# A change to a kernel

A Trainium2 kernel in raw Bass. Each change is traced through the code before it is run; then its result is given, and at the end why.

## The inputs

From the reference program:

~~~python
kernel_name = 'mk_gnn_resnorm_d1_gnn_r16_65e711'
~~~

The reference program's inputs, by name, type and shape:

~~~text
x: float32 [3125, 128]
src: int32 [100000]
dst: int32 [100000]
L0_gnn_ln1_g: float32 [2, 128]
L0_gnn_ln1_b: float32 [2, 128]
L0_gnn_Wl: float32 [2, 128, 256]
L0_gnn_bl: float32 [2, 256]
L0_gnn_Wr: float32 [2, 128, 256]
L0_gnn_br: float32 [2, 256]
L0_gnn_att: float32 [2, 2, 128]
L0_gnn_gat_b: float32 [2, 256]
L0_gnn_proj_W: float32 [2, 256, 128]
L0_gnn_proj_b: float32 [2, 128]
L0_gnn_ln2_g: float32 [2, 128]
L0_gnn_ln2_b: float32 [2, 128]
L0_gnn_W1: float32 [2, 128, 512]
L0_gnn_b1: float32 [2, 512]
L0_gnn_W2: float32 [2, 512, 128]
L0_gnn_b2: float32 [2, 128]
~~~

## The kernel

This version passes the check below. Parts that the changes do not touch are left out, as marked.

~~~python
from contextlib import ExitStack
import concourse.bass as bass
from concourse import mybir
F32 = mybir.dt.float32
BF16 = mybir.dt.bfloat16
I32 = mybir.dt.int32
I16 = mybir.dt.int16
ALU = mybir.AluOpType
ACT = mybir.ActivationFunctionType
AX = mybir.AxisListType.X
P = 128
N, D, H, L, MLP, E = 3125, 128, 2, 2, 512, 100000
HD = H * D
EPS = 1e-5
SLOPE = 0.2
K = 2
UE = K * P
NU = -(-E // UE)
UJ = -(-NU // P)
ULAST = E - (NU - 1) * UE
W = 32
S = 16
HW = H * W
NB = -(-N // W)
NT = -(-N // P)
NP = NT * P
M = 2
ROWS = 18
TILE = 16
NO = -(-(NU + 1) // M)
RING = 16
RELS = 4
TJ = -(-E // (P * P))
EFULL = (TJ - 1) * P * P
ETILES = (E - EFULL) // P
EREST = E - EFULL - ETILES * P
RC = D + 2
PAD = 1 << 13
BIG = 2.0 ** 100
TOP = 2.0 ** 96
SLOTS = 32
TRASH = SLOTS
DRIFT = 32
REST_ROWS = N - (NT - 1) * P
PIECES = -(-P // REST_ROWS)
LAST_WIN = (N - 1) // S - 1
LOST_SLOT = (LAST_WIN + 1) % SLOTS
LOST = (LAST_WIN - SLOTS + 1) // 8 + 1
CUBE = 0.044715
ROOT = 0.7978845608028654
UT = 5
assert NT % UT == 0 and N * UE == 8 * E and RING * 8 == P and K == 2 and RING % M == 0
def gnn(nc, x, src, dst, ln1_g, ln1_b, Wl, bl, Wr, br, att, gat_b, proj_W, proj_b, ln2_g, ln2_b, W1, b1,
        W2, b2, out):
    tables = [nc.dram_tensor(f"table{i}", (NP + P, H * RC), F32, kind="Internal").ap() for i in range(L)]
    xr_splits = [nc.dram_tensor(f"xr_split{i}", (3 * (NP + P), HD), BF16, kind="Internal").ap() for i in range(L)]
    x_mid = nc.dram_tensor("x_mid", (NP + P, D), F32, kind="Internal").ap()
    rel_d = nc.dram_tensor("rel_d", (UJ * P * UE,), I16, kind="Internal").ap()
    with ExitStack() as ctx:
        def sb(name, shape, dt):
            return ctx.enter_context(nc.sbuf_tensor(name, shape, dt))
# ... lines 62 to 69 left out
        sel = sb("sel", [P, H, 3, W], F32)
# ... lines 71 to 98 left out
        acc = sb("acc", [P, SLOTS + 1, D + 1], F32)
        psum_z = [ctx.enter_context(nc.psum_tensor(f"psum{i}", [P, 512], F32)) for i in range(8)]
        sems = []
        def end_phase():
            nums = sorted(q.num for q in sems)
            runs = [i for i in range(len(nums)) if i == 0 or nums[i] != nums[i - 1] + 1] + [len(nums)]
            for i, j in zip(runs, runs[1:]):
                nc.gpsimd.dma_reset(range(nums[i], nums[j - 1] + 1))
                nc.gpsimd.sem_clear(range(nums[i], nums[j - 1] + 1))
            nc.all_engine_barrier()
            sems.clear()
        names = [0]
        def scratch(build, *args):
            names[0] += 1
            with ExitStack() as inner:
                def sbi(name, shape, dt):
                    return inner.enter_context(nc.sbuf_tensor(f"{name}_{names[0]}", shape, dt))
                with ExitStack() as si:
                    def semi(name):
                        sems.append(si.enter_context(nc.semaphore(f"{name}_{names[0]}")))
                        return sems[-1]
                    build(nc, sbi, semi, psum_z, *args)
                    end_phase()
# ... lines 122 to 150 left out
def setup(nc, sb, sem, ps, g):
# ... lines 152 to 185 left out
    last = sb("last", [P, NU], F32)
# ... lines 187 to 210 left out
    NFULL = N // P
    FU = NU // P
    LISTS = 16 * 8
    with nc.Block() as block:
# ... lines 215 to 242 left out
            def const(ins):
                n[0] += 1
                ins.then_inc(consts, 1)
                pool.wait_ge(consts, n[0])
# ... lines 247 to 275 left out
        CONSTS = 15 + K * H
        @block.vector
        def _(v):
            n = [0]
            def link(ins):
                n[0] += 1
                ins.then_inc(chain, 1)
                v.wait_ge(chain, n[0])
# ... lines 284 to 362 left out
            for j in range(2 * TJ):
                v.wait_ge(turned, j + 1)
                to = src_t[:, j, :] if j < TJ else dst_t[:, (j - TJ) * P:(j - TJ) * P + P]
                v.tensor_copy(to, ps[3 + j % 2][:, 0:P]).then_inc(copied, 1)
            v.wait_ge(copied, 2 * TJ)
# ... lines 368 to 373 left out
        def _(act):
            act.wait_ge(averaged, 1)
            def tick(k, at, turn):
                i = at(0)
                hold(act, squared, i)
                act.activation(ps[7][:, 0:D], tile(xs, i), ACT.Square, bias=g["neg_mean"][:, bass.ds(i, 1)],
                               accum_out=g["var"][:, bass.ds(i, 1)]).then_inc(squared, 1)
            tiles(act, tick, 0, 0)
            act.wait_ge(squared, NT)
        @block.tensor
        def _(pe):
# ... lines 385 to 394 left out
            for j in range(2 * TJ):
                if j >= 2:
                    pe.wait_ge(copied, j - 1)
                pe.transpose(ps[3 + j % 2][:, 0:P], src_f[:, j, :] if j < TJ else dst_df[:, j - TJ, :],
                             g["ident"][:, :]).then_inc(turned, 1)
def hold(eng, semaphore, value, gate=None):
    if isinstance(value, int) and value <= 0:
        return
    eng.wait_ge(semaphore, value)
    if gate is not None:
        eng.sem_inc(gate)
def tiles(eng, tick, lo, tail):
    for k in range(2 * UT):
        tick(k % UT, lambda c, k=k: k + c, k // UT)
    with eng.Fori(2, NT // UT) as g:
        r = {c: eng.snap(g * UT + c) for c in range(lo, UT + 1)}
        for k in range(UT):
            tick(k, lambda c, k=k: r[k + c], g)
    for k in range(tail):
        tick(k, lambda c, k=k: NT + k + c, NT // UT)
def has(i, lag):
    return not isinstance(i, int) or 0 <= i - lag < NT
def tile(ap, i):
    return ap[:, bass.ds(i, 1), :].rearrange("p a d -> p (a d)")
def row_bc(ap, n):
    return ap.unsqueeze(2).to_broadcast([ap.shape[0], ap.shape[1], n])
def load_weights(sp, w, given, layer, first, others):
    l1 = slice(layer, layer + 1)
    def column(i, name):
        return w["gcol"][:, i:i + 1], given[name][l1].rearrange("l f -> f l")
    for done, loads in (
        (first, [
# ... lines 427 to 449 left out
def project_nodes(nc, sb, sem, ps, wts, given, s):
# ... lines 451 to 479 left out
    FIRST, OTHERS = 16 * 8, 16 * (9 + 17)
    bank_t = [0, 1, 2, 0, 1]
    bank_p = [3, 4, 5, 3, 4]
    with nc.Block() as block:
        @block.sync
        def _(sp):
            load_weights(sp, w, given, 0, weights_in, others_in)
            load_weights(sp, wts[1], given, 1, others_in, others_in)
            def tick(k, at, turn):
                i = at(0)
                if has(i, 3):
                    hold(sp, row_ready, at(-2), gate)
                    sp.dma_start(s["tables"][0][bass.ds(at(-3) * P, P), :],
                                 row[:, (k - 3) % UT, :, :].rearrange("p h c -> p (h c)")
                                 ).then_inc(row_out[(k - 3) % UT], 16)
                if has(i, 5):
                    hold(sp, split_ready, at(-4), gate)
                    sp.dma_start(s["xr_splits"][0][bass.ds(at(-5) * (3 * P), 3 * P), :
                                               ].rearrange("(n q) c -> n (q c)", q=3),
                                 split[:, k, :, :].rearrange("p q c -> p (q c)")).then_inc(split_out[k], 16)
# ... lines 500 to 523 left out
        def _(v):
            n = [0]
            def link(ins):
                n[0] += 1
                ins.then_inc(chain, 1)
                v.wait_ge(chain, n[0])
# ... lines 530 to 533 left out
            def tick(k, at, turn):
                i = at(0)
                if has(i, 0):
                    hold(v, xn_turned, at(-4))
                    v.tensor_scalar(xn[:, k, :], tile(xs, i), neg_mean[:, bass.ds(i, 1)], rstd[:, bass.ds(i, 1)],
                                    ALU.add, ALU.mult).then_inc(xn_ready, 1)
                if has(i, 2):
                    kk = (k - 2) % UT
                    pp = ps[bank_p[kk]]
                    hold(v, proj_ready, at(-1))
                    hold(v, row_out[kk], (turn if k >= 2 else turn - 1) * 16)
                    v.tensor_tensor(row[:, kk, :, 0:D], pp[:, 0:HD].rearrange("p (h d) -> p h d", h=H),
                                    w["blr"][:, 0:HD].rearrange("p (h d) -> p h d", h=H), ALU.add
# ... lines 547 to 564 left out
        def _(act):
# ... lines 566 to 568 left out
            def tick(k, at, turn):
# ... lines 570 to 575 left out
                if has(i, 3):
                    kk = (k - 3) % UT
                    hold(act, proj_read, at(-2))
                    hold(act, split_out[kk], (turn if k >= 3 else turn - 1) * 16)
                    act.copy(split[:, kk, 0, :], xrf[:, kk, :]).then_inc(hi_ready, 1)
                if has(i, 4):
                    kk = (k - 4) % UT
                    hold(act, rest_ready, at(-3))
                    act.copy(split[:, kk, 1, :], rest[:, kk, :]).then_inc(mid_ready, 1)
            tiles(act, tick, -4, 4)
        @block.tensor
        def _(pe):
            pe.wait_ge(weights_in, FIRST)
            def tick(k, at, turn):
                i = at(0)
                if has(i, 0):
                    hold(pe, xn_ready, at(1))
                    hold(pe, h_ready, at(-1))
                    pe.transpose(ps[bank_t[k]][:, 0:P], xn[:, k, :], s["ident"][:, :]).then_inc(xn_turned, 1)
                if has(i, 1):
                    kk = (k - 1) % UT
                    hold(pe, h_ready, at(0))
                    hold(pe, proj_read, at(-2))
                    pe.matmul(ps[bank_p[kk]][:, :], hT[:, kk, :], w["wlr"][:, :], start=True, stop=True
                              ).then_inc(proj_ready, 1)
            tiles(pe, tick, -2, 1)
def begin_layer(nc, sb, sem, ps, s, layer):
    state = sem("state")
    moved = sem("moved")
    with nc.Block() as block:
        @block.gpsimd
        def _(pool):
            pool.memset(s["step"][:, :], 0.0).then_inc(state, 1)
            pool.memset(s["count"][:, :], 0.0).then_inc(state, 1)
            pool.tensor_copy(s["win_col"][:, :], s["win_col0"][:, :]).then_inc(state, 1)
            pool.tensor_copy(s["row_no"][:, :], s["row_no0"][:, :]).then_inc(state, 1)
            pool.tensor_copy(s["at_x"][:, :], s["at_x0"][:, :]).then_inc(state, 1)
            pool.tensor_copy(s["at_s"][:, :], s["at_s0"][:, :]).then_inc(state, 1)
            pool.tensor_copy(s["at_a"][:, :], s["at_a0"][:, :]).then_inc(state, 1)
            pool.wait_ge(state, 7)
        @block.vector
        def _(v):
            v.memset(s["fresh"][:, 0:1], TOP).then_inc(moved, 1)
            v.memset(s["acc"][:, 0, :], 0.0).then_inc(moved, 1)
            v.tensor_scalar(s["tab_x"][:, :], s["at_x0"][:, :], 3.0 * S, None, ALU.mult).then_inc(moved, 1)
            v.tensor_copy(s["tab_a"][:, :], s["at_a0"][:, :]).then_inc(moved, 1)
            v.tensor_copy(s["tab_s"][:, :], s["tab_s0"][:, :]).then_inc(moved, 1)
            v.wait_ge(state, 7)
            set_dests(v, s, layer, moved, make_dests(v, s, layer, moved, 5))
def make_dests(v, s, layer, moved, n):
    valid = s["valid"][:, :]
    v.tensor_scalar(valid, s["tile_no"][:, :], 8.0, 8.0, ALU.mult, ALU.add).then_inc(moved, 1)
    v.wait_ge(moved, n + 1)
    v.tensor_scalar(valid, valid, s["count"][:, :], s["gen"][0:1, :], ALU.is_equal, ALU.subtract).then_inc(moved, 1)
    v.wait_ge(moved, n + 2)
    v.tensor_scalar(valid, valid, 1.0, 1.0, ALU.add, ALU.min).then_inc(moved, 1)
    v.wait_ge(moved, n + 3)
    n += 3
    for q in range(PIECES if layer == L - 1 else 1):
        d = s["dest"][:, q, :]
        v.tensor_scalar(d, s["tile_no"][:, :], float(P), float(REST_ROWS * q - lost_row(layer)), ALU.mult, ALU.add
                        ).then_inc(moved, 1)
        v.wait_ge(moved, n + 1)
        v.tensor_tensor(d, d, valid, ALU.mult).then_inc(moved, 1)
        n += 2
    return n
def set_dests(v, s, layer, moved, n):
    v.wait_ge(moved, n)
    for q in range(PIECES if layer == L - 1 else 1):
        v.tensor_scalar(s["tab_d"][:, q, :], s["dest"][:, q, :], float(lost_row(layer)), None, ALU.add
                        ).then_inc(moved, 1)
        n += 1
    v.wait_ge(moved, n)
def lost_row(layer):
    return (NT - 1) * P if layer == L - 1 else NP
def of_step(w):
    return [u for u in range(w * M, w * M + M) if 0 <= u < NU]
def behind(w):
    return [u for u in range(w * M - 1, w * M + M - 1) if 0 <= u < NU]
def behind_of(u):
    return (u + 1) // M
def node_step(t):
    return min(behind_of(t * TILE + 20), NO - 1) + 8
def edge_pass(nc, sb, sem, ps, wts, s, layer):
    last = layer == L - 1
    w, wn = wts[layer], wts[min(layer + 1, L - 1)]
    rows_in = [sem(f"rows_in{i}") for i in range(ROWS)]
    xr_in = [sem(f"xr_in{i}") for i in range(4 * M)]
    rel_in = [sem(f"rel_in{i}") for i in range(RING // RELS)]
    oh_ready = sem("oh_ready")
    z_ready = sem("z_ready")
    lz_ready = sem("lz_ready")
    diff_ready = sem("diff_ready")
    base_ready = sem("base_ready")
    score_ready = sem("score_ready")
    held = sem("held")
    low_ready = sem("low_ready")
    low2_ready = sem("low2_ready")
    both_ready = sem("both_ready")
    run_ready = sem("run_ready")
    next_ready = sem("next_ready")
    max_ready = sem("max_ready")
    carried = sem("carried")
    ex_ready = sem("ex_ready")
    ex_turned = sem("ex_turned")
    wgt_ready = sem("wgt_ready")
    sums_ready = sem("sums_ready")
    added = sem("added")
    half_added = sem("half_added")
    cleared = sem("cleared")
    begun = sem("begun")
    moved = sem("moved")
    listed = sem("listed")
    xo_in = [sem(f"xo_in{i}") for i in range(2)]
    staged = sem("staged")
    comb_ready = sem("comb_ready")
    den_ready = sem("den_ready")
    inv_ready = sem("inv_ready")
    an_ready = sem("an_ready")
    an_turned = sem("an_turned")
    gt_ready = sem("gt_ready")
    proj_ready = sem("proj_ready")
# ... lines 698 to 713 left out
    down_ready = sem("down_ready")
    z2_ready = sem("z2_ready")
    x2_ready = sem("x2_ready")
    mean1_ready = sem("mean1_ready")
# ... lines 718 to 720 left out
    xn1_ready = sem("xn1_ready")
    if last:
        x0_in = [sem(f"x0_in{i}") for i in range(2)]
        xe_ready = sem("xe_ready")
        y_out = [sem(f"y_out{i}") for i in range(2)]
    else:
        x2_out = [sem(f"x2_out{i}") for i in range(2)]
        ones_set = sem("ones_set")
        xn1_turned = sem("xn1_turned")
        h1_ready = sem("h1_ready")
        next_proj = sem("next_proj")
        row_made = sem("row_made")
        xrf_ready = sem("xrf_ready")
        row_ready = sem("row_ready")
        hi_ready = sem("hi_ready")
        rest_ready = sem("rest_ready")
        mid_ready = sem("mid_ready")
        split_ready = sem("split_ready")
        row_out = [sem(f"row_out{i}") for i in range(2)]
        split_out = [sem(f"split_out{i}") for i in range(2)]
    rows = sb("rows", [P, ROWS, K, H, RC], F32)
    relb = sb("relb", [3 * W, RING, UE], I16)
    oh = sb("oh", [3 * W, 2 * M, UE], BF16)
    xrw = sb("xrw", [3 * W, 4 * M, HD], BF16)
    lz = sb("lz", [P, M, H * UE], F32)
    diff = sb("diff", [P, RING * K, HW], BF16)
    base = sb("base", [P, 2 * M, K * H, W], F32)
    hold_s = sb("hold_s", [P, 4 * M, P], F32)
    low = sb("low", [P, M], F32)
    low2 = sb("low2", [HW, M], F32)
    both = sb("both", [HW, M], F32)
    nxt = sb("nxt", [HW, M], F32)
    peak = sb("peak", [P, 4 * M], F32)
    ex = sb("ex", [P, 2 * M, P], F32)
    wgt = sb("wgt", [P, 2 * M, K * HW], F32)
    hop = sb("hop", [1, NU], F32)
    ci = sb("ci", [1, 1], I32)
    cf = sb("cf", [1, 1], F32)
    tf = sb("tf", [1, NT + 1], F32)
    nm, acc = s["nm"], s["acc"]
    def two(name, shape, dt=F32):
        return [sb(f"{name}{i}", [P] + shape, dt) for i in range(2)]
    xo = two("xo", [D])
    stg = sb("stg", [P, 9, D + 1], F32)
    rden = two("rden", [H, 1])
    an = two("an", [H, D])
    gT = two("gT", [H, P])
    y1 = sb("y1", [P, D], F32)
    x1 = two("x1", [D])
    sums = sb("sums", [P, 4], F32)
    mean = sb("mean", [P, 4], F32)
    var = sb("var", [P, 4], F32)
    std = sb("std", [P, 4], F32)
    rstd = sb("rstd", [P, 4], F32)
    junk1 = sb("junk1", [P, D], F32)
    junk2 = sb("junk2", [P, D], F32)
    xn2 = two("xn2", [D])
    h2 = two("h2", [P])
    am = two("am", [MLP])
    am2 = sb("am2", [P, MLP], F32)
    arg = two("arg", [MLP])
    ge = two("ge", [MLP // P, P])
    y2 = sb("y2", [P, D], F32)
    x2 = two("x2", [D])
    xn1 = two("xn1", [D])
    if last:
        x0 = two("x0", [D])
        xe = two("xe", [D])
    else:
        xe = x2
        h1 = two("h1", [P])
        row = two("row", [H, RC])
        dots = sb("dots", [P, H, D], F32)
        xrf = two("xrf", [HD])
        rest = two("rest", [HD])
        split = two("split", [3, HD], BF16)
    HALF = RING // 2
    STEPS = NO + 7
    END = node_step(NT - 1) + 19
    def scores(g):
        return ps[2 + g % 2]
    def bank(t):
        return ps[6 + t % 2] if t < NT - 1 else ps[0]
    def col2(t):
        return 0 if t % 2 == 0 else 2
    def col1(t):
        return 3 if t % 2 == 0 else 1
    def nodes(i, at):
        return [t for t in range(NT) if node_step(t) + at == i]
    def place(u):
        return u % (4 * M)
    with nc.Block() as block:
        @block.gpsimd
        def _(pool):
            for u in range(NU):
                if u >= 2 * M and u % M == 0:
                    pool.wait_ge(z_ready, u - M)
                for t in range(K):
                    c = u * K + t
                    pool.indirect_dma_start(rows[:, u % ROWS, t, :, :].rearrange("p h c -> p (h c)"), None,
                                            s["tables"][layer][0:NP, :],
                                            bass.IndirectOffsetOnAxis(ap=s["src_t"][:, c // P, c % P:c % P + 1], axis=0)
                                            ).then_inc(rows_in[u % ROWS], 16)
            for k in range(ROWS):
                pool.wait_ge(rows_in[k], len(range(k, NU, ROWS)) * 16 * K)
        @block.sync
        def _(sp):
            def rels(i):
                n = min(RELS, NU - i)
                c = i % RING // RELS
                hold(sp, z_ready, i + RELS - RING)
                sp.dma_start(relb[:, RELS * c:RELS * c + n, :].rearrange("p k e -> p (k e)"),
                             s["rel_d"][i * UE:(i + n) * UE].partition_broadcast(3 * W)).then_inc(rel_in[c], 16)
            def ranges(i):
                for u in of_step(i):
                    x = sp.value_load(s["tab_x"][0:1, u:u + 1], min_val=0, max_val=3 * S * (NP // S - 2))
                    hold(sp, z_ready, u - 4 * M + 1)
                    sp.dma_start(xrw[:, place(u), :], s["xr_splits"][layer][bass.ds(x, 3 * W), :]
                                 ).then_inc(xr_in[place(u)], 16)
            rels(0)
# ... lines 841 to 843 left out
            for i in range(END):
# ... lines 845 to 848 left out
                for t in nodes(i, -2):
                    hold(sp, x1_ready, t - 1)
                    n = N - t * P if t == NT - 1 and layer == 0 else P
                    old = s["x"] if layer == 0 else s["x_mid"]
                    sp.dma_start(xo[t % 2][0:n, :], old[t * P:t * P + n, :]).then_inc(xo_in[t % 2], 16)
                if last:
                    for t in nodes(i, 4):
                        hold(sp, xe_ready, t - 1)
                        n = N - t * P if t == NT - 1 else P
                        sp.dma_start(x0[t % 2][0:n, :], s["x"][t * P:t * P + n, :]).then_inc(x0_in[t % 2], 16)
                    for t in nodes(i, 13):
                        sp.wait_ge(xn1_ready, t + 1)
                        if t == NT - 1:
                            for c in range(2):
                                sp.wait_ge(y_out[c], 16 * PIECES * len(range(c, NT - 1, 2)))
                        for q in range(1 if t == NT - 1 else PIECES):
                            n = min(REST_ROWS, P - q * REST_ROWS)
                            to = sp.value_load(s["tab_d"][0:1, q, t:t + 1], min_val=0, max_val=N - n)
                            sp.dma_start(s["out"][bass.ds(to, n), :], xn1[t % 2][q * REST_ROWS:q * REST_ROWS + n, :]
                                         ).then_inc(y_out[t % 2], 16)
                else:
                    for t in nodes(i, 11):
                        to = sp.value_load(s["tab_d"][0:1, 0, t:t + 1], min_val=0, max_val=NP)
                        sp.wait_ge(x2_ready, t + 1)
                        sp.dma_start(s["x_mid"][bass.ds(to, P), :], x2[t % 2][:, :]).then_inc(x2_out[t % 2], 16)
                    for t in nodes(i, 16):
                        to = sp.value_load(s["tab_d"][0:1, 0, t:t + 1], min_val=0, max_val=NP)
                        sp.wait_ge(row_ready, t + 1)
                        sp.dma_start(s["tables"][layer + 1][bass.ds(to, P), :],
                                     row[t % 2][:, :, :].rearrange("p h c -> p (h c)")).then_inc(row_out[t % 2], 16)
                    for t in nodes(i, 18):
                        to = sp.value_load(s["tab_d"][0:1, 0, t:t + 1], min_val=0, max_val=NP)
                        sp.wait_ge(split_ready, t + 1)
                        sp.dma_start(s["xr_splits"][layer + 1][bass.ds(to * 3, 3 * P), :
                                                               ].rearrange("(n q) c -> n (q c)", q=3),
                                     split[t % 2][:, :, :].rearrange("p q c -> p (q c)")).then_inc(split_out[t % 2], 16)
# ... lines 885 to 889 left out
            for c in range(2):
                n = len(range(c, NT, 2))
                sp.wait_ge(xo_in[c], 16 * n)
                if last:
                    sp.wait_ge(x0_in[c], 16 * n)
                    sp.wait_ge(y_out[c], 16 * (PIECES * n - (PIECES - 1 if c == (NT - 1) % 2 else 0)))
                else:
                    sp.wait_ge(x2_out[c], 16 * n)
                    sp.wait_ge(row_out[c], 16 * n)
                    sp.wait_ge(split_out[c], 16 * n)
        @block.tensor
        def _(pe):
            def score(u):
                g = u // M
                out = scores(g)[:, u % M * P:u % M * P + P]
                pe.wait_ge(lz_ready, u + 1)
                if u % M == 0:
                    pe.wait_ge(base_ready, g + 1)
# ... lines 908 to 917 left out
                    m.then_inc(score_ready, 1)
            def project(u):
                z = ps[u % M]
                pe.wait_ge(rows_in[u % ROWS], (u // ROWS + 1) * (16 * K))
                pe.wait_ge(xr_in[place(u)], (u // (4 * M) + 1) * 16)
                pe.wait_ge(oh_ready, u // M + 1)
                hold(pe, lz_ready, u - M + 1)
                for h in range(H):
                    for t in range(K):
                        o = h * UE + t * P
                        pe.matmul(z[:, o:o + P], rows[:, u % ROWS, t, h, 0:D], s["ident"][:, :], is_transpose=True,
                                  start=(h == 0 and t == 0), stop=False, skip_group_check=True)
                for h in range(H):
                    m = pe.matmul(z[:, h * UE:h * UE + UE], xrw[:, place(u), h * D:h * D + D], oh[:, u % (2 * M), :],
                                  start=False, stop=(h == H - 1), skip_group_check=True)
                m.then_inc(z_ready, 1)
            def node_work(i):
                for t in nodes(i, 1):
                    pe.wait_ge(an_ready, t + 1)
                    for h in range(H):
                        m = pe.transpose(bank(t)[:, h * P:h * P + P], an[t % 2][:, h, :], s["ident"][:, :])
                    m.then_inc(an_turned, 1)
                for t in nodes(i, 2):
                    pe.wait_ge(gt_ready, t + 1)
                    for h in range(H):
                        m = pe.matmul(bank(t)[:, 0:D], gT[t % 2][:, h, :], w["pw"][:, h, :], start=(h == 0),
                                      stop=(h == H - 1))
                    m.then_inc(proj_ready, 1)
                for t in nodes(i, 6):
                    pe.wait_ge(h2_ready, t + 1)
                    for c in range(MLP // P):
                        m = pe.matmul(bank(t)[:, c * P:c * P + P], w["w1"][:, c * P:c * P + P], h2[t % 2][:, :],
                                      start=True, stop=True)
                    m.then_inc(up_ready, 1)
                for t in nodes(i, 14):
                    if not last:
                        pe.wait_ge(h1_ready, t + 1)
                        pe.matmul(bank(t)[:, :], h1[t % 2][:, :], wn["wlr"][:, :], start=True, stop=True
                                  ).then_inc(next_proj, 1)
                for t in nodes(i, 0):
                    pe.wait_ge(staged, t + 1)
                    if t < NT - 1:
                        hold(pe, z2_ready if last else xrf_ready, t - 1)
                    else:
                        pe.wait_ge(lz_ready, NU)
                    for h in range(H):
                        for c in range(3):
                            for m in range(P // W):
                                mm = pe.matmul(bank(t)[m * W:m * W + W, h * (D + 1):h * (D + 1) + D + 1],
                                               s["sel"][:, h, c, :], stg[:, 2 * m + c, :], start=(c == 0),
                                               stop=(c == 2), skip_group_check=True)
                    mm.then_inc(comb_ready, 1)
            for i in range(END):
                for t in nodes(i, 5):
                    pe.wait_ge(xn2_ready, t + 1)
                    pe.transpose(bank(t)[:, 0:P], xn2[t % 2][:, :], s["ident"][:, :]).then_inc(xn2_turned, 1)
                for t in nodes(i, 13):
                    if not last:
                        pe.wait_ge(xn1_ready, t + 1)
                        pe.transpose(bank(t)[:, 0:P], xn1[t % 2][:, :], s["ident"][:, :]).then_inc(xn1_turned, 1)
                for t in nodes(i, 9):
                    pe.wait_ge(gelu_ready, t + 1)
                    for c in range(MLP // P):
                        m = pe.matmul(bank(t)[:, 0:D], ge[t % 2][:, c, :], w["w2"][:, c, :], start=(c == 0),
                                      stop=(c == MLP // P - 1))
                    m.then_inc(down_ready, 1)
                old = behind(i - 6)
                if old:
                    pe.wait_ge(wgt_ready, i - 5)
                    hold(pe, added, i - 6)
                    for u in old:
                        c = (u + 1) % M * (D + 1)
                        for t in range(K):
                            for h in range(H):
                                o = t * HW + h * W
                                m = pe.matmul(ps[5][o:o + W, c:c + D + 1], wgt[:, (u + 1) % (2 * M), o:o + W],
                                              rows[:, u % ROWS, t, h, 0:D + 1], start=True, stop=True)
                    m.then_inc(sums_ready, 1)
                for j in range(M):
                    if (i - 1) * M + j in of_step(i - 1):
                        score((i - 1) * M + j)
                    if j == M - 1:
                        node_work(i)
                    if i * M + j in of_step(i):
                        project(i * M + j)
                    old = behind(i - 4)
                    if j == 0 and old:
                        pe.wait_ge(ex_ready, i - 3)
                        hold(pe, wgt_ready, i - 4)
                        for u in old:
                            c = (u + 1) % M * P
# ... lines 1009 to 1011 left out
        def _(act):
            def relu(u):
                act.wait_ge(z_ready, u + 1)
                hold(act, score_ready, u // M)
                act.activation(lz[:, u % M, :], ps[u % M][:, :], ACT.Relu).then_inc(lz_ready, 1)
            for i in range(END):
                new = of_step(i - 1)
# ... lines 1019 to 1021 left out
                if old:
# ... lines 1023 to 1025 left out
                    o = (old[0] + 1) % (2 * M)
                    act.copy(wgt[:, o:o + n, :].rearrange("p u c -> p (u c)"), ps[4][:, c * P:(c + n) * P]
                             ).then_inc(wgt_ready, 1)
                for u in new[1:]:
# ... lines 1030 to 1035 left out
                for t in nodes(i, 14):
                    if not last:
                        act.wait_ge(xn1_turned, t + 1)
                        hold(act, next_proj, t - 1)
# ... lines 1040 to 1056 left out
                    act.activation(std[:, c:c + 2], var[:, c:c + 2], ACT.Sqrt, bias=s["eps_t"][:, 0:1], scale=1.0 / D
                                   ).then_inc(std2_ready, 1)
                elif first:
                    c = col2(first[0])
                    act.activation(std[:, c:c + 1], var[:, c:c + 1], ACT.Sqrt, bias=s["eps_t"][:, 0:1], scale=1.0 / D
                                   ).then_inc(std2_ready, 1)
                elif second:
                    c = col1(second[0])
                    act.activation(std[:, c:c + 1], var[:, c:c + 1], ACT.Sqrt, bias=s["eps_t"][:, 0:1], scale=1.0 / D
                                   ).then_inc(std1_ready, 1)
                for t in nodes(i, 8):
                    act.wait_ge(arg_ready, t + 1)
                    act.activation(arg[t % 2][:, :], arg[t % 2][:, :], ACT.Tanh, scale=ROOT).then_inc(tanh_ready, 1)
                for t in nodes(i, 7):
                    act.wait_ge(up_ready, t + 1)
                    hold(act, gelu_ready, t - 1)
                    for c in range(MLP // P):
                        m = act.activation(am[t % 2][:, c * P:c * P + P], bank(t)[:, c * P:c * P + P], ACT.Identity,
                                           bias=w["b1_col"][:, c:c + 1])
                    m.then_inc(a_ready, 1)
                    act.wait_ge(a_ready, t + 1)
                    hold(act, arg_ready, t)
                    act.activation(am2[:, :], am[t % 2][:, :], ACT.Square).then_inc(sq_ready, 1)
                new = of_step(i - 2)
                if new:
                    o = place(new[0])
                    n = len(new)
                    act.wait_ge(score_ready, i - 1)
                    hold(act, ex_ready, i - 4)
                    act.copy(hold_s[:, o:o + n, :].rearrange("p u c -> p (u c)"), scores(i - 2)[:, 0:n * P]
                             ).then_inc(held, 1)
                old = behind(i - 3)
                for u in old:
                    act.wait_ge(max_ready, i - 2)
                    hold(act, ex_turned, i - 4)
                    m = act.activation(ex[:, (u + 1) % (2 * M), :], hold_s[:, place(u), :], ACT.Exp,
                                       bias=peak[:, place(u + 1):place(u + 1) + 1], scale=-1.0)
                if old:
                    m.then_inc(ex_ready, 1)
                for t in nodes(i, 0):
                    act.wait_ge(added, min(behind_of(t * TILE + 20), NO - 1) + 1)
                    hold(act, comb_ready, t)
                    o = act.value_load(s["tab_s"][0:1, t:t + 1], min_val=0, max_val=SLOTS - 8)
                    act.copy(stg[:, 0:8, :].rearrange("p a c -> p (a c)"),
                             acc[:, bass.ds(o, 8), :].rearrange("p a c -> p (a c)"))
                    o = act.value_load(s["tab_s"][0:1, t + 1:t + 2], min_val=0, max_val=SLOTS - 8)
                    act.copy(stg[:, 8, :], acc[:, bass.ds(o, 1), :].rearrange("p a c -> p (a c)")).then_inc(staged, 1)
                for t in nodes(i, 10):
                    act.wait_ge(mean1_ready, t + 1)
                    hold(act, var1_ready, t)
                    c = col1(t)
                    act.activation(junk1[:, :], xe[t % 2][:, :], ACT.Square, bias=mean[:, c:c + 1],
                                   accum_out=var[:, c:c + 1]).then_inc(var1_ready, 1)
                for t in nodes(i, 3):
                    act.wait_ge(mean2_ready, t + 1)
                    hold(act, var2_ready, t)
                    c = col2(t)
                    act.activation(junk2[:, :], x1[t % 2][:, :], ACT.Square, bias=mean[:, c:c + 1],
                                   accum_out=var[:, c:c + 1]).then_inc(var2_ready, 1)
                if not last:
                    for t in nodes(i, 15):
                        act.wait_ge(xrf_ready, t + 1)
                        hold(act, split_out[t % 2], t // 2 * 16)
                        act.copy(split[t % 2][:, 0, :], xrf[t % 2][:, :]).then_inc(hi_ready, 1)
                    for t in nodes(i, 16):
                        act.wait_ge(rest_ready, t + 1)
                        act.copy(split[t % 2][:, 1, :], rest[t % 2][:, :]).then_inc(mid_ready, 1)
        @block.vector
        def _(v):
            def one_hot(i):
                for u in of_step(i):
                    if u % RELS == 0 or u == of_step(i)[0]:
                        v.wait_ge(rel_in[u % RING // RELS], (u // RING + 1) * 16)
                    m = v.tensor_scalar(oh[:, u % (2 * M), :], relb[:, u % RING, :], s["win_col"][0:3 * W, 0:1], None,
                                        ALU.is_equal)
                m.then_inc(oh_ready, 1)
            def differ(c):
                o = c % 2 * HALF
                n = min(HALF, NU - c * HALF)
                v.tensor_tensor(diff[:, o * K:(o + n) * K, :],
                                s["row_no"][:, :].unsqueeze(1).to_broadcast([P, n * K, HW]),
                                row_bc(s["cyc_t"][:, c * HALF * K:(c * HALF + n) * K], HW), ALU.not_equal
                                ).then_inc(diff_ready, 1)
            def lowest(b):
                new = of_step(b)
                n, o = len(new), place(new[0])
                c = b % 8 * M + 1
                f = s["fresh"][0:HW, b * M:b * M + M] if b < NO - 1 else s["fresh"][0:HW, NU + 1 - M:NU + 1]
                v.wait_ge(held, b + 1)
                hold(v, both_ready, b)
                if n < M:
                    v.memset(low[:, n:M], TOP).then_inc(low_ready, 1)
                v.tensor_reduce(low[:, 0:n], hold_s[:, o:o + n, :], AX, ALU.min).then_inc(low_ready, 2 if n == M else 1)
                v.wait_ge(low_ready, 2 * b + 2)
                v.tensor_copy(low2[:, :], low[HW:P, :]).then_inc(low2_ready, 1)
                v.wait_ge(low2_ready, b + 1)
                v.tensor_tensor(both[:, :], low[0:HW, :], low2[:, :], ALU.min).then_inc(both_ready, 1)
                v.wait_ge(both_ready, b + 1)
                if c == 1:
                    v.wait_ge(carried, b // 8 + 1)
                v.tensor_tensor_scan(nm[:, c:c + M], f, both[:, :], nm[:, c - 1:c], ALU.max, ALU.min
                                     ).then_inc(run_ready, 1)
                v.wait_ge(run_ready, b + 1)
# ... lines 1160 to 1166 left out
                for t in range(K):
                    m = v.tensor_tensor(peak[t * HW:t * HW + HW, o:o + M], nxt[:, :], nm[:, c - 1:c - 1 + M], ALU.min)
                m.then_inc(max_ready, 1)
            def bases(i):
# ... lines 1171 to 1183 left out
            def next_pass():
                v.wait_ge(added, NO)
                v.scalar_tensor_tensor(hop[:, :], s["at_s"][:, :], float(TRASH), s["at_a"][:, :], ALU.add, ALU.subtract
                                       ).then_inc(moved, 1)
# ... lines 1188 to 1190 left out
                v.scalar_tensor_tensor(s["at_a"][:, :], hop[:, :], s["gen"][0:1, :], s["at_a"][:, :], ALU.mult, ALU.add
                                       ).then_inc(moved, 1)
                v.tensor_scalar(s["at_x"][:, :], s["at_x"][:, :], s["step"][0:1, :], float(NP // S - 2), ALU.add, ALU.min
                                ).then_inc(moved, 1)
                v.tensor_scalar(s["at_s"][:, :], s["at_s"][:, :], s["step"][0:1, :], None, ALU.add).then_inc(moved, 1)
# ... lines 1196 to 1220 left out
                v.tensor_scalar(tf[:, :], tf[:, :], s["step"][0:1, :], 0.5, ALU.mult, ALU.mult).then_inc(moved, 1)
                return make_dests(v, s, layer, moved, 19)
            v.tensor_copy(nm[:, 0:1], nm[:, (NU - 1) // M % 8 * M + (NU - 1) % M + 1:
                                         (NU - 1) // M % 8 * M + (NU - 1) % M + 2]).then_inc(carried, 1)
            b, halves = [0], [0]
            if not last:
                for i in range(2):
                    v.memset(row[i][:, :, D:D + 1], 1.0).then_inc(ones_set, 1)
            if layer == 0:
                v.memset(xo[(NT - 1) % 2][:, :], 0.0).then_inc(begun, 1)
            if last:
                v.memset(x0[(NT - 1) % 2][:, :], 0.0).then_inc(begun, 1)
            v.wait_ge(carried, 1)
# ... lines 1234 to 1236 left out
            for i in range(END):
                for u in behind(i - 7):
                    j = v.value_load(s["tab_a"][0:1, u:u + 1], min_val=0, max_val=TRASH)
                    v.wait_ge(sums_ready, i - 6)
                    hold(v, added, i - 7)
                    a = acc[:, bass.ds(j, 1), :].rearrange("p a c -> p (a c)")
                    c = (u + 1) % M * (D + 1)
                    m = v.scalar_tensor_tensor(a, a, s["keep"][:, u:u + 1], ps[5][:, c:c + D + 1], ALU.mult, ALU.add)
                    if u == behind(i - 7)[-1]:
                        m.then_inc(added, 1)
                    else:
                        halves[0] += 1
                        m.then_inc(half_added, 1)
                        v.wait_ge(half_added, halves[0])
                for t in nodes(i, 1):
                    c = bank(t)[:, 0:H * (D + 1)].rearrange("p (h c) -> p h c", h=H)
                    v.wait_ge(comb_ready, t + 1)
                    v.tensor_scalar(rden[t % 2][:, :, :], c[:, :, D:D + 1], 1e-16, None, ALU.add).then_inc(den_ready, 1)
                    v.wait_ge(den_ready, t + 1)
# ... lines 1256 to 1271 left out
                for t in nodes(i, 10):
                    c = col1(t)
                    v.wait_ge(down_ready, t + 1)
                    v.scalar_tensor_tensor(y2[:, :], bank(t)[:, 0:D], 0.5, w["b2_row"][:, :], ALU.mult, ALU.add
                                           ).then_inc(z2_ready, 1)
                    v.wait_ge(z2_ready, t + 1)
                    if last:
                        v.tensor_tensor(x2[t % 2][:, :], y2[:, :], x1[t % 2][:, :], ALU.add).then_inc(x2_ready, 1)
                        v.wait_ge(x2_ready, t + 1)
# ... lines 1281 to 1284 left out
                        v.wait_ge(xe_ready, t + 1)
                    else:
                        hold(v, x2_out[t % 2], t // 2 * 16)
                        hold(v, xn1_ready, t - 1)
# ... lines 1289 to 1292 left out
                for t in nodes(i, 15):
                    if not last:
                        v.wait_ge(next_proj, t + 1)
                        hold(v, row_out[t % 2], t // 2 * 16)
# ... lines 1297 to 1300 left out
                        v.tensor_tensor(xrf[t % 2][:, :], bank(t)[:, HD:2 * HD], wn["blr"][:, HD:2 * HD], ALU.add
                                        ).then_inc(xrf_ready, 1)
                        v.wait_ge(row_made, t + 1)
                        for h in range(H):
# ... lines 1305 to 1320 left out
                if first:
                    t = first[0]
                    c = col2(t)
                    n = 2 if second else 1
                    v.wait_ge(std2_ready, t + 1)
                    v.reciprocal(rstd[:, c:c + n], std[:, c:c + n]).then_inc(rstd2_ready, 1)
# ... lines 1327 to 1330 left out
                for t in second:
                    c = col1(t)
                    if not first:
# ... lines 1334 to 1336 left out
                        v.wait_ge(rstd1_ready, b[0])
                    if last:
                        hold(v, y_out[t % 2], t // 2 * (16 * PIECES))
                    else:
                        hold(v, xn1_turned, t - 1)
                    v.tensor_scalar(xn1[t % 2][:, :], xe[t % 2][:, :], mean[:, c:c + 1], rstd[:, c:c + 1], ALU.add,
# ... lines 1343 to 1349 left out
                for t in nodes(i, 8):
                    v.wait_ge(tanh_ready, t + 1)
                    hold(v, down_ready, t - 1)
                    v.scalar_tensor_tensor(ge[t % 2][:, :, :].rearrange("p c n -> p (c n)"), arg[t % 2][:, :], 1.0,
                                           am[t % 2][:, :], ALU.add, ALU.mult).then_inc(gelu_ready, 1)
                if not last:
                    for t in nodes(i, 16):
                        v.wait_ge(hi_ready, t + 1)
# ... lines 1358 to 1363 left out
                if i == node_step(LOST - 1) + 1:
                    a = acc[:, LOST_SLOT:LOST_SLOT + 2, :].rearrange("p a c -> p (a c)")
                    v.wait_ge(staged, LOST)
                    v.tensor_scalar(a, a, s["gen"][:, 0:1], None, ALU.mult).then_inc(cleared, 1)
                    v.wait_ge(cleared, 1)
                if i == STEPS + 1:
                    tables_moved = next_pass()
            v.wait_ge(listed, 1)
            v.wait_ge(staged, NT)
            v.tensor_tensor(s["tab_s"][:, :], tf[:, :], s["tab_s0"][:, :], ALU.add).then_inc(moved, 1)
            set_dests(v, s, layer, moved, tables_moved + 1)
_INS = ['x', 'src', 'dst', 'L0_gnn_ln1_g', 'L0_gnn_ln1_b', 'L0_gnn_Wl', 'L0_gnn_bl', 'L0_gnn_Wr', 'L0_gnn_br',
        'L0_gnn_att', 'L0_gnn_gat_b', 'L0_gnn_proj_W', 'L0_gnn_proj_b', 'L0_gnn_ln2_g', 'L0_gnn_ln2_b', 'L0_gnn_W1',
        'L0_gnn_b1', 'L0_gnn_W2', 'L0_gnn_b2']
_OUTS = [((N, D), 'float32')]
def kernel(**inputs):
# ... lines 1380 to 1385 left out
    for name in _INS:
        a = _np.ascontiguousarray(inputs[name])
        arrays[f"in_{name}_dram"] = a
        args.append(nc.dram_tensor(f"in_{name}_dram", a.shape, _mybir.dt.from_np(a.dtype), kind="ExternalInput").ap())
    for i, (shape, dtype) in enumerate(_OUTS):
        dt = _mybir.dt.from_np(_np.dtype(dtype))
        args.append(nc.dram_tensor(f"out_{i}_dram", shape, dt, kind="ExternalOutput").ap())
    gnn(nc, *args)
    r = _run(nc, [arrays], core_ids=[0])
    got = tuple(r.results[0][f"out_{i}_dram"] for i in range(len(_OUTS)))
    return got[0]
~~~

## The check

Each version is built for the chip and then run in the instruction-level simulator with its race detector on. The run must end, and the outputs must be finite and agree with the reference within bounds. A version can fail by a data race, a semaphore race, a deadlock, NaN or inf, wrong values, a read of memory that it has not written, or a refusal by the build. The simulator fills memory that was never written with NaN and refuses most reads of bytes that still belong to an earlier tile.

## Change 1, to the kernel above

~~~diff
--- before.py
+++ after.py
@@ -655,7 +655,7 @@
 def behind_of(u):
     return (u + 1) // M
 def node_step(t):
-    return min(behind_of(t * TILE + 20), NO - 1) + 8
+    return min(behind_of(t * TILE + 20), NO - 1) + 9
 def edge_pass(nc, sb, sem, ps, wts, s, layer):
     last = layer == L - 1
     w, wn = wts[layer], wts[min(layer + 1, L - 1)]
@@ -761,7 +761,7 @@
     def two(name, shape, dt=F32):
         return [sb(f"{name}{i}", [P] + shape, dt) for i in range(2)]
     xo = two("xo", [D])
-    stg = sb("stg", [P, 9, D + 1], F32)
+    stg = two("stg", [9, D + 1])
     rden = two("rden", [H, 1])
     an = two("an", [H, D])
     gT = two("gT", [H, P])
@@ -954,19 +954,20 @@
                         pe.wait_ge(h1_ready, t + 1)
                         pe.matmul(bank(t)[:, :], h1[t % 2][:, :], wn["wlr"][:, :], start=True, stop=True
                                   ).then_inc(next_proj, 1)
-                for t in nodes(i, 0):
-                    pe.wait_ge(staged, t + 1)
-                    if t < NT - 1:
-                        hold(pe, z2_ready if last else xrf_ready, t - 1)
-                    else:
-                        pe.wait_ge(lz_ready, NU)
-                    for h in range(H):
-                        for c in range(3):
-                            for m in range(P // W):
+                for h, tl in [(0, nodes(i, -1)), (1, nodes(i, 0))]:
+                    for t in tl:
+                        pe.wait_ge(staged, t + 1)
+                        if t < NT - 1:
+                            hold(pe, z2_ready if last else xrf_ready, t - 1)
+                        else:
+                            pe.wait_ge(lz_ready, NU)
+                        for m in range(P // W):
+                            for c in range(3):
                                 mm = pe.matmul(bank(t)[m * W:m * W + W, h * (D + 1):h * (D + 1) + D + 1],
-                                               s["sel"][:, h, c, :], stg[:, 2 * m + c, :], start=(c == 0),
+                                               s["sel"][:, h, c, :], stg[t % 2][:, 2 * m + c, :], start=(c == 0),
                                                stop=(c == 2), skip_group_check=True)
-                    mm.then_inc(comb_ready, 1)
+                        if h == H - 1:
+                            mm.then_inc(comb_ready, 1)
             for i in range(END):
                 for t in nodes(i, 5):
                     pe.wait_ge(xn2_ready, t + 1)
@@ -1093,14 +1094,14 @@
                                        bias=peak[:, place(u + 1):place(u + 1) + 1], scale=-1.0)
                 if old:
                     m.then_inc(ex_ready, 1)
-                for t in nodes(i, 0):
+                for t in nodes(i, -2):
                     act.wait_ge(added, min(behind_of(t * TILE + 20), NO - 1) + 1)
-                    hold(act, comb_ready, t)
+                    hold(act, comb_ready, t - 1)
                     o = act.value_load(s["tab_s"][0:1, t:t + 1], min_val=0, max_val=SLOTS - 8)
-                    act.copy(stg[:, 0:8, :].rearrange("p a c -> p (a c)"),
+                    act.copy(stg[t % 2][:, 0:8, :].rearrange("p a c -> p (a c)"),
                              acc[:, bass.ds(o, 8), :].rearrange("p a c -> p (a c)"))
                     o = act.value_load(s["tab_s"][0:1, t + 1:t + 2], min_val=0, max_val=SLOTS - 8)
-                    act.copy(stg[:, 8, :], acc[:, bass.ds(o, 1), :].rearrange("p a c -> p (a c)")).then_inc(staged, 1)
+                    act.copy(stg[t % 2][:, 8, :], acc[:, bass.ds(o, 1), :].rearrange("p a c -> p (a c)")).then_inc(staged, 1)
                 for t in nodes(i, 10):
                     act.wait_ge(mean1_ready, t + 1)
                     hold(act, var1_ready, t)
~~~

### Trace

1. Hunks in order.
- `node_step`: `+ 8` becomes `+ 9`, so every node phase, END and the LOST clear move one step later.
- `stg`: one [P, 9, 129] F32 buffer becomes two.
- PE `node_work`: the combine into `bank(t)` splits, head 0 at phase -1 and head 1 at phase 0. The loops over m and c swap, the operand is `stg[t % 2]`, and `comb_ready` rises only after head 1.
- ACT: staging moves from phase 0 to phase -2, its hold goes from `comb_ready, t` to `comb_ready, t - 1`, and it writes `stg[t % 2]`.

2. Real step numbers. NU = 391, NO = 196, STEPS = 203, NT = 25. node_step(0) = 10+9 = 19, node_step(1) = 18+9 = 27, node_step(12) = 106+9 = 115, node_step(22) = 186+9 = 195, node_step(23) = 194+9 = 203, node_step(24) = 195+9 = 204. Tiles are 8 steps apart, except that 23 and 24 are 1 apart. END = 223. All phase differences are as before; only the relation to the edge steps changes by one.

3. Does staging see finished sums? ACT waits `added` at min(behind_of(16t+20), NO-1)+1, unchanged. For t = 0 that is 11. The vector engine at iteration i adds group i-7, so `added` reaches 11 in iteration 17, which is the staging iteration 19-2. For t = 24 it is 196, in iteration 202, again the staging iteration. The wait is on a value, so the data is complete either way.

4. Can ACT waiting on the same vector iteration close a cycle? The add at vector iteration i is its first work and waits `sums_ready, i - 6`. PE at iteration j raises it to j-5, so PE iteration i-1 supplies it, near its start. That PE work waits `wgt_ready` at i-6, made by ACT in a copy that stands before staging in the loop. Vector iteration i-1 must also have ended; its printed ACT needs, such as `tanh_ready` and `hi_ready`, come from ACT iterations up to i-1. No printed wait points back to ACT after the staging of iteration i.

5. Is `comb_ready, t - 1` enough with two buffers? Tile t overwrites the buffer of tile t-2. Value t-1 means tiles 0 to t-2 have raised it. The raise is on the last head-1 matmul, and the Trainium skill states that MATMULs start and complete in program order, so the head-0 reads of that tile are done too. For t = 2 the value is 1, tile 0; for t = 24 it is 23, tile 22. For t = 0 and 1 the hold is skipped and the buffers are fresh. The write-after-read closes here.

6. The close pair at the end. PE iteration 203 handles head 0 of tile 24 first, waiting `staged` 25, then head 1 of tile 23. ACT stages 23 at iteration 201 and 24 at 202, so 25 is reached without anything PE does in 203: staging 24 needs `comb_ready` 23, tile 22, from iteration 195. `comb_ready` then becomes 24 at the end of 203 (tile 23) and 25 in 204 (tile 24), in tile order. The vector engine waits for 24 at iteration 204 and 25 at 205. Counts agree.

7. Is `bank(t)` free one step earlier? In layer 0 PE holds `xrf_ready, t - 1`, meaning tile t-2 has passed phase 15. That is vector iteration node_step(t)-16+15 = node_step(t)-1, now the same iteration as head 0 on PE. For t = 2: PE iteration 34, vector iteration 34 on tile 0. The vector side waits `next_proj` from PE phase 14, iteration 33, and `row_out` from an older tile. Its adds need PE iteration 33. The node tiles in flight there are at phases 7 and 15, so no same-iteration `an_turned` is needed. `bases`, `lowest` and the lines around are partly left out; nothing printed needs PE's later work of iteration 34. The second `project` of that step is delayed, which costs time only. In the last layer `z2_ready, t - 1` comes from phase 10, iteration node_step(t)-6.

8. Does anything touch the bank between the two heads? Tile t-2 has no bank use after phase 15 (phase 10 when last), tile t-1 has the other bank, and tile 24 has ps[0] after `lz_ready, NU`. The vector read waits for `comb_ready`, so it is after both heads. No PSUM collision arises.

9. Accumulation bits. Each (h, m) group is now c = 0, 1, 2 back to back in quadrant m. The Trainium skill says a first matmul clears bits, not data, over bank × quadrant. When head 1 starts, head 0 is complete in columns 0 to 128, and its data stays. Head 1 writes columns 129 to 257, within 512. The swap leaves every sum the same.

10. Does the vector engine now overrun `acc` while ACT reads it? Before its `comb_ready` wait at node_step+1, the vector engine may add up to group behind+3 rather than behind+2, with units up to 16t+26. A unit covers about 8 nodes and a slot 16, so unit 16t+21 sits near slot 8t+10.5, above the staged 8t to 8t+8. Adds to a staged slot would wrap only 32 slots, about 64 units, later. Units 16t+21 to 16t+24 were already unordered against staging, and any unit past 16t+20 that hit a staged slot would make the sum itself incomplete. One more group goes further away from the staged slots.

11. LOST clear. LOST = 21, LOST_SLOT = 3, clear at iteration node_step(20)+1 = 180, after `staged` 21 (ACT iteration 177). Vector adds there have reached group 173, units up to 346, near window 173, well before window 194 reuses slot 3. Tile 21 reads slots 8 to 16, disjoint from 3 and 4.

12. `next_pass` at iteration 204 waits `added, NO`, reached at 202. `tab_s` is rewritten only after `staged, NT`, so the moved `value_load` reads are ordered before it. The middle of `next_pass` is left out; nothing printed there hangs on node_step.

13. Names and space. The only printed `stg` uses are the ACT copies and the PE matmul, all now indexed. Growth is 9·129·4 = 4644 bytes per partition; the edge pass buffers as printed sum to about 119,000 bytes, plus 17,028 for `acc` and tables partly unseen, against roughly 208 KiB. An overflow looks unlikely, though the total cannot be formed.

14. Weighing. No fault was found. The riskiest access is head 0 writing `bank(t)` in the iteration where tile t-2 is still being read; `hold(pe, z2_ready if last else xrf_ready, t - 1)` now runs for head 0 too and closes it. The buffer reuse closes by `hold(act, comb_ready, t - 1)`. Remaining doubt is in unseen waits and space. The forecast is that it passes.

Verdict before the run: it passes the check (chance of passing: 87 in 100).

### Result

The version passed the check. It also gave the right result on a Trainium2 chip.

## Why change 1 passed

A near version deadlocked:

~~~text
DeadlockException: Deadlock detected!
simulate(): machine quiescent with 5 timeline(s) still parked — deadlock:
  Core 0: ACT waits for PE, PE waits for ACT.
  The program has branches, so an instruction said to be still to come may never run.
  Core 0: ACT is stuck at I-27051 (TensorLoad, kernel.py:1100): comb_ready_4 (Sem204) is 23 and must be >= 24. PE I-12193 (Matmult, kernel.py:966) adds 1 on each pass of its loop, and PE is stuck in that loop at I-21852; 24 more instructions would add to it.
[cut]
~~~

From that version to this one:

~~~diff
--- before.py
+++ after.py
@@ -762,5 +762,5 @@
         return [sb(f"{name}{i}", [P] + shape, dt) for i in range(2)]
     xo = two("xo", [D])
-    stg = sb("stg", [P, 9, D + 1], F32)
+    stg = two("stg", [9, D + 1])
     rden = two("rden", [H, 1])
     an = two("an", [H, D])
@@ -965,5 +965,5 @@
                             for c in range(3):
                                 mm = pe.matmul(bank(t)[m * W:m * W + W, h * (D + 1):h * (D + 1) + D + 1],
-                                               s["sel"][:, h, c, :], stg[:, 2 * m + c, :], start=(c == 0),
+                                               s["sel"][:, h, c, :], stg[t % 2][:, 2 * m + c, :], start=(c == 0),
                                                stop=(c == 2), skip_group_check=True)
                         if h == H - 1:
@@ -1097,10 +1097,10 @@
                 for t in nodes(i, -2):
                     act.wait_ge(added, min(behind_of(t * TILE + 20), NO - 1) + 1)
-                    hold(act, comb_ready, t)
+                    hold(act, comb_ready, t - 1)
                     o = act.value_load(s["tab_s"][0:1, t:t + 1], min_val=0, max_val=SLOTS - 8)
-                    act.copy(stg[:, 0:8, :].rearrange("p a c -> p (a c)"),
+                    act.copy(stg[t % 2][:, 0:8, :].rearrange("p a c -> p (a c)"),
                              acc[:, bass.ds(o, 8), :].rearrange("p a c -> p (a c)"))
                     o = act.value_load(s["tab_s"][0:1, t + 1:t + 2], min_val=0, max_val=SLOTS - 8)
-                    act.copy(stg[:, 8, :], acc[:, bass.ds(o, 1), :].rearrange("p a c -> p (a c)")).then_inc(staged, 1)
+                    act.copy(stg[t % 2][:, 8, :], acc[:, bass.ds(o, 1), :].rearrange("p a c -> p (a c)")).then_inc(staged, 1)
                 for t in nodes(i, 10):
                     act.wait_ge(mean1_ready, t + 1)
~~~

The place that could most easily break is PE iteration 203. `for h, tl in [(0, nodes(i, -1)), (1, nodes(i, 0))]` takes head 0 of tile 24 before head 1 of tile 23, because `node_step` gives 203 and 204 for those two tiles and spaces the others 8 apart. Head 0 of tile 24 waits `staged` 25. Only head 1 of tile 23 raises `comb_ready` to 24.

With `hold(act, comb_ready, t - 1)`, staging tile 24 needs 23, which tile 22 gave at iteration 195, so `staged` reaches 25 without help from PE iteration 203. The second `stg` makes the weaker hold safe: tile t overwrites only the bytes of tile t-2, and t-1 covers both heads of that tile.

The near version kept one buffer and `hold(act, comb_ready, t)`. Its message has ACT I-27051 on `comb_ready_4` at 23, needing 24, with PE waiting for ACT. That is tile 24's staging. PE's own wait is cut from the message; likely it is `pe.wait_ge(staged, t + 1)` for tile 24.

The deciding rule, that a blocked wait holds back all later work on its engine, rests on the code's order; the message, in which ACT and PE wait for each other, agrees with it. The chip run of this version was right; the near version on a chip is not run.

The trace in hindsight. The deciding step is 6, which walked iterations 203 and 204 in PE's order and found that staging tile 24 needs only 23; step 5 closed the buffer reuse that this allows. One false step, 2: "All phase differences are as before". Staging moved from phase 0 to -2 and head 0 from 0 to -1, so the distances between staging, head 0 and head 1 changed; steps 5 to 7 use the right phases. The 119,000-byte sum recounts (119,252). Steps 4, 7 and 12 rested partly on left-out lines, step 10 on approximate slots, step 13 on a total that cannot be formed. The pass settles space and these orderings for the simulated inputs; the correct chip run adds only that this run came out right.

To carry over. When a two-stage handshake is split so that the next tile's first part precedes the current tile's second part on one engine, walk the closest pair of tiles and check that no hold asks for a count which the blocked engine raises only later. Relaxing such a hold by one needs a second buffer.
